# A change to a kernel

A Trainium2 kernel in raw Bass for eight cores. Each change is traced through the code before it is run; then its result is given, and at the end why.

## The inputs

From the reference program:

~~~python
kernel_name = 'mk_decoder_preln_d2_seqx_r4_8ad909'
~~~

The reference program's inputs, by name, type and shape, before any split over the cores:

~~~text
x: float32 [16, 128, 256]
ctx_1024: float32 [16, 128, 256]
mask_S2_ff1: float32 [128]
mask_BxS2_bk0: bool [16, 128]
L0_attn_Wq: float32 [256, 256]
L0_attn_Wk: float32 [256, 256]
L0_attn_Wv: float32 [256, 256]
L0_attn_Wo: float32 [256, 256]
L0_attn_bo: float32 [256]
L0_attn_rel_emb: float32 [17]
L0_xattn_Wq: float32 [256, 256]
L0_xattn_bq: float32 [256]
L0_xattn_Wk: float32 [256, 256]
L0_xattn_bk: float32 [256]
L0_xattn_Wv: float32 [256, 256]
L0_xattn_bv: float32 [256]
L0_xattn_Wo: float32 [256, 256]
L0_xattn_bo: float32 [256]
L0_ffn_gate_w: float32 [16, 256]
L0_ffn_w_gate_up: float32 [16, 256, 256]
L0_ffn_w_down: float32 [16, 128, 256]
L0_ffn_shared_w_gate: float32 [704, 256]
L0_ffn_shared_w_up: float32 [704, 256]
L0_ffn_shared_w_down: float32 [256, 704]
L0_ffn_shared_gate_w: float32 [1, 256]
L1_attn_Wq: float32 [256, 256]
L1_attn_Wk: float32 [256, 256]
L1_attn_Wv: float32 [512, 256]
L1_attn_Wg: float32 [512, 256]
L1_attn_Wgk1: float32 [32, 256]
L1_attn_Wgk2: float32 [256, 32]
L1_attn_bgk2: float32 [256]
L1_attn_Wout: float32 [256, 512]
L1_attn_rms_w: float32 [128]
L1_xattn_Wq: float32 [256, 256]
L1_xattn_bq: float32 [256]
L1_xattn_Wk: float32 [256, 256]
L1_xattn_bk: float32 [256]
L1_xattn_Wo: float32 [256, 256]
L1_xattn_bo: float32 [256]
L1_ffn_weight: float32 [256, 256]
L1_ffn_alpha: float32 [1]
L1_ffn_bias: float32 [256]
~~~

## The kernel

This version passes the check below. Parts that the changes do not touch are left out, as marked.

~~~python
from contextlib import ExitStack
import numpy as np
import concourse.bass as bass
from concourse import mybir
F32 = mybir.dt.float32
F32R = mybir.dt.float32r
I32 = mybir.dt.int32
U8 = mybir.dt.uint8
ALU = mybir.AluOpType
ACT = mybir.ActivationFunctionType
AX = mybir.AxisListType.X
NCORES = 8
P = 128
NSEQ = 16
T = NSEQ // NCORES
D = 256
# ... lines 17 to 23 left out
EPS = 1e-5
# ... lines 25 to 32 left out
H1 = 4
DV = 512
# ... lines 35 to 50 left out
N_CONST = _lay(CONST_AT, (("ident", P), ("hmask", HC), ("par", 2), ("means", 2 * P), ("trim", P), ("tri16", NE * NE), ("ones", P)))
# ... lines 52 to 68 left out
g_qk_ps g_qk g_gk_ps g_gk g_z_ps g_v_ps g_v g_g_ps g_gate g_abs g_min g_exp g_ln g_cum g_dq g_dk0 g_dk1 g_eq g_ek
g_qx g_kx g_a_ps g_at g_o_ps g_sq g_ss_ps g_ve g_rr g_wo g_y g_out_ps g_acc0 g_acc1 atz
# ... lines 71 to 78 left out
def build(nc, A, out):
    with ExitStack() as ctx:
        def sb(name, shape, dt=F32):
            return ctx.enter_context(nc.sbuf_tensor("on_chip_" + name, shape, dt))
        S = {n: ctx.enter_context(nc.semaphore(n)) for n in SEMS}
        PS = ctx.enter_context(nc.psum_tensor("PS", [P, 8, 512], F32))
# ... lines 85 to 112 left out
        l_wo = carve(late, 3072, DV // P, D)
# ... lines 114 to 123 left out
        ident, hmask, par, means, trim, ones = (const_of(n) for n in ("ident", "hmask", "par", "means", "trim", "ones"))
# ... lines 125 to 131 left out
        mhalf = sb("mhalf", [P, H1])
# ... lines 133 to 196 left out
        g_gate = slots(1536, DV)
        g_at = [part(base, 2, 2, P) for base in (5120, 7168)]
        g_sq = [part(base, H1, P) for base in (3072, 2048)]
        g_gk = [part(base, P) for base in (3584, 2560)]
        g_ss = [part(base, H1) for base in (3712, 2688)]
        g_rr = [part(base, H1) for base in (3720, 2696)]
# ... lines 203 to 270 left out
        def _(sp):
# ... lines 272 to 295 left out
            load(l_wo[:, :, :], "l_wo", "ld_gla")
# ... lines 297 to 308 left out
        def _(gp):
# ... lines 310 to 314 left out
            def bias(layer, t, what):
# ... lines 316 to 319 left out
                gp.tensor_tensor(X[:, t], X[:, t], row(what), ALU.add).then_inc(S["biased"], 1)
# ... lines 321 to 343 left out
            def keys_by_head(t, c):
                gp.wait_ge(S["x_k"], 1)
                gp.tensor_tensor(km[:, t, c * HC:(c + 1) * HC, :], over(kx[:, c, t, :], 1, HC), over(hmask, 2, P),
                                 ALU.mult).then_inc(S["km"], 1)
            def x_sum_low(t, q):
# ... lines 349 to 351 left out
                gp.tensor_tensor(scores_of(n, 2), pair[:, :, :, 0], pair[:, :, :, 1], ALU.add)\
                    .then_inc(S["x_sum_low"], 1)
            def x_levels(half):
                part = o2_part[:, half]
                gp.wait_ge(S["x_part"], half + 1)
                gp.tensor_tensor(part[:, :, 0], part[:, :, 0], part[:, :, 1], ALU.add).then_inc(S["x_ctx0"], 1)
                gp.wait_ge(S["x_ctx0"], 2 * half + 1)
                gp.tensor_tensor(cx[:, 0, half * P:(half + 1) * P].rearrange("p (h d) -> p h d", h=8), part[:, :, 0],
                                 part[:, :, 2], ALU.add).then_inc(S["x_ctx0"], 1)
# ... lines 361 to 425 left out
            def g_rms(t):
                gp.wait_ge(S["g_ve"], t + 1)
                gp.tensor_tensor(g_rr[t], g_ss[t], mhalf[:, :], ALU.pow).then_inc(S["g_rr"], 1)
# ... lines 429 to 446 left out
        def _(act):
# ... lines 448 to 682 left out
            def g_silu(t):
                act.wait_ge(S["g_g_ps"], t + 1)
                act.activation(g_gate[t], PS[:, t, :], ACT.Silu).then_inc(S["g_gate"], 1)
            def g_squares(t):
                for n in range(2):
                    act.wait_ge(S["g_o_ps"], 2 * t + n + 1)
                    if n:
                        act.wait_ge(S["g_y"], 2 * t + 1)
                    act.activation(g_sq[t][:, 2 * n:2 * n + 2], turned(t, n).rearrange("p (h t) -> p h t", h=2),
                                   ACT.Square).then_inc(S["g_sq"], 1)
# ... lines 693 to 737 left out
        def _(pe):
# ... lines 739 to 742 left out
            def keep_warm(n, bank=0, operand=ident):
                for _ in range(n):
                    pe.matmul(PS[:, bank, 0:P], operand, operand, start=True, stop=True)
# ... lines 746 to 910 left out
            keep_warm(16, 0, xq[:, 0, 0, :])
# ... lines 912 to 914 left out
            keep_warm(4, 0, xq[:, 0, 0, :])
# ... lines 916 to 998 left out
            keep_warm(6)
# ... lines 1000 to 1037 left out
                for t in range(T):
                    for i, (h, w) in enumerate(halves):
                        m = pe.matmul(down_sum(b, t), h[:, b % NW, t * P:(t + 1) * P], w[:, e % NDN],
                                      start=(i == 0), stop=(i == len(halves) - 1))
                m.then_inc(S["d_ps"], 1)
            pe.wait_ge(S["ln_T"], nth(L_E, T - 1))
            pe.wait_ge(S["ld_router"], DMA)
            pe.wait_ge(S["m_k"], 1)
            for t in range(T):
                m = product(PS[:, 4, t * (NE + 1):(t + 1) * (NE + 1)], lambda c: xnT[:, c, t, :],
                            lambda c: gwT[:, c, :])
            m.then_inc(S["r_ps"], 1)
            gate_up(0)
            gate_up(1)
            for b in range(NB):
                if b + 2 < NB:
                    gate_up(b + 2)
                if b == NS:
                    pe.wait_ge(S["logits"], 1)
                    pe.wait_ge(S["w_step"], 1)
                if b == 3:
                    pe.wait_ge(S["w_tot"], 1)
                    pe.wait_ge(S["m_k"], 1)
                    pe.matmul(PS[:, 5, 0:1], ones, f_stat[:, 0:1], start=True, stop=True).then_inc(S["w_mean"], 1)
                if plain(b):
                    plain_down(b)
                else:
                    down(b)
            def g_gk1(t):
                pe.wait_ge(S["ld_gla"], 6 * DMA)
                pe.wait_ge(S["ln_T"], nth(L_G, t))
                product(PS[0:LR, t, 0:P], lambda c: l_gk1[:, c, :], lambda c: xnT[:, c, t, :])\
                    .then_inc(S["g_gk_ps"], 1)
            def g_qks(t):
                pe.wait_ge(S["ld_gla"], 6 * DMA)
                pe.wait_ge(S["ln_T"], nth(L_G, t))
                for n, w in enumerate((l_wq, l_wk)):
                    for oc in range(DC):
                        m = product(PS[:, 6 + t, n * D + oc * P:n * D + (oc + 1) * P],
                                    lambda c: w[:, c, oc * P:(oc + 1) * P], lambda c: xnT[:, c, t, :])
                m.then_inc(S["g_qk_ps"], 1)
            def g_z(t):
                pe.wait_ge(S["g_gk"], t + 1)
                if t:
                    pe.wait_ge(S["m_kq"], 1)
                else:
                    pe.wait_ge(S["m_hide"], 3)
                for oc in range(DC):
                    m = pe.matmul(PS[:, 2 + t, oc * P:(oc + 1) * P], l_gk2[:, oc * P:(oc + 1) * P],
                                  g_gk[t][0:LR, :], start=True, stop=True)
                m.then_inc(S["g_z_ps"], 1)
            def g_values(t):
                pe.wait_ge(S["ld_gla"], 6 * DMA)
                pe.wait_ge(S["ln_T"], nth(L_G, t))
                product(PS[:, 4 + t, :], lambda c: xnT[:, c, t, :], lambda c: l_wv[:, c, :]).then_inc(S["g_v_ps"], 1)
            def g_gates(t):
                pe.wait_ge(S["g_gk"], t + 1)
                for h in range(H1):
                    m = product(PS[:, t, h * P:(h + 1) * P], lambda c: l_wg[:, c, h * P:(h + 1) * P],
                                lambda c: xnT[:, c, t, :])
                m.then_inc(S["g_g_ps"], 1)
            def g_scores(t):
                pe.wait_ge(S["g_qk"], t + 1)
                pe.wait_ge(S["g_kx"], t + 1)
                pe.wait_ge(S["g_qx"], t + 1)
                for n in range(NCB):
                    w = CB * (n + 1)
                    for c in range(DC):
                        o = (c * NCB + n) * 2 * CB
                        m = pe.matmul(PS[0:w, 6 + t, o:o + 2 * CB], k_block(t, n)[:, c, :],
                                      g_qx[t][:, c, n].rearrange("p r t -> p (r t)"), start=True, stop=True)
                m.then_inc(S["g_a_ps"], 1)
            def g_attend(t):
                pe.wait_ge(S["g_at"], t + 1)
                pe.wait_ge(S["g_v"], t + 1)
                pe.wait_ge(S["g_min"], t + 1)
                for h in range(H1):
                    m = pe.matmul(turned(t, h // 2)[:, (h % 2) * P:(h % 2 + 1) * P], g_v[t][:, h * P:(h + 1) * P],
                                  g_at[t][:, h % 2, h // 2, :], start=True, stop=True)
                    if h % 2:
# ... lines 1118 to 1139 stand in the diff
                    m = product(PS[:, 3, oc * D:(oc + 1) * D], lambda c: m_wq[:, c, oc * P:(oc + 1) * P],
                                lambda c: mkT[:, c].rearrange("p t k -> p (t k)"))
                m.then_inc(S["m_kq_ps"], 1)
            def m_bias():
                pe.wait_ge(S["m_hide"], 2)
                product(PS[:, 2, 0:D], lambda c: m_nbq[:, c, :], lambda c: mkT[:, c].rearrange("p t k -> p (t k)"))\
                    .then_inc(S["m_kb_ps"], 1)
            def m_scores(t):
                pe.wait_ge(S["m_kq"], 1)
                pe.wait_ge(S["ln_T"], nth(L_M, t))
                product(PS[:, 2 + t, 0:P], lambda c: xnT[:, c, t, :], lambda c: m_kq[:, c, t, :])\
                    .then_inc(S["m_s_ps"], 1)
            def m_turn(t):
                pe.wait_ge(S["m_exp"], t + 1)
                pe.transpose(PS[:, 4 + t, P:2 * P], m_e[t], ident).then_inc(S["m_pT_ps"], 1)
            def m_attend(t):
                pe.wait_ge(S["m_v"], 1)
                pe.wait_ge(S["m_pT"], t + 1)
                pe.matmul(PS[:, 6 + t, D:2 * D], m_pT[t], m_v[:, t, :], start=True, stop=True).then_inc(S["m_o_ps"], 1)
            def f_out(t):
                pe.wait_ge(S["w_step"], 5)
                pe.wait_ge(S["ln_T"], nth(L_F, t))
                product(PS[:, 2 + t, 0:D], lambda c: xnT[:, c, t, :], lambda c: f_w[:, c, :]).then_inc(S["f_out_ps"], 1)
            def gap_warm(n):
                pe.wait_ge(S["acc"], NE - 1)
                keep_warm(n, 5)
            m_fold()
            m_bias()
            gap_warm(5)
            ln_T(L_G,0)
            gap_warm(4)
            ln_T(L_G,1)
            g_qks(0)
            g_gk1(0)
            g_gk1(1)
            g_z(0)
            g_z(1)
            g_gates(0)
            g_gates(1)
            g_qks(1)
            g_values(0)
            g_values(1)
            g_scores(0)
            g_scores(1)
            g_attend(0)
# ... lines 1185 to 1193 stand in the diff
            m_scores(0)
            m_scores(1)
            m_turn(0)
            m_turn(1)
            m_attend(0)
            m_attend(1)
            keep_warm(1)
            keep_warm(2)
            keep_warm(1)
            keep_warm(0)
            ln_T(L_F,0)
            ln_T(L_F,1)
            f_out(0)
            f_out(1)
            keep_warm(2)
        @block.vector
        def _(dv):
            def ln_stats(layer, t):
                i = nth(layer, t) - 1
                if layer:
                    dv.wait_ge(S["x_done"], nth(layer - 1, t))
                dv.bn_stats(ln_st[:, i, :], X[:, t]).then_inc(S["ln_stats"], 1)
                dv.wait_ge(S["ln_stats"], i + 1)
                dv.bn_aggr(ln_mv[:, i, :], ln_st[:, i, :]).then_inc(S["ln_aggr"], 1)
                dv.wait_ge(S["ln_aggr"], i + 1)
                dv.tensor_scalar(ln_var[:, i:i + 1], ln_mv[:, i, 1:2], EPS, None, ALU.add).then_inc(S["ln_var"], 1)
            def ln_apply(layer, t):
                i = nth(layer, t) - 1
                dv.wait_ge(S["ln_rstd"], i + 1)
                dv.tensor_scalar(xn[:, t], X[:, t], ln_mv[:, i, 0:1], ln_rs[:, i:i + 1], ALU.subtract, ALU.mult)\
                    .then_inc(S["ln_xn"], 1)
            def norm(layer):
                for t in range(T):
                    ln_stats(layer, t)
                for t in range(T):
                    ln_apply(layer, t)
            def a_split(t):
                dv.wait_ge(S["ld_const"], 2 * DMA)
                dv.wait_ge(S["a_k_ps"], t + 1)
                dv.tensor_tensor(a_km[:, t], over(two(PS[:, 4 + t, 0:D]), 2, 2), over(over(par, 1, DC), 3, P), ALU.mult)\
                    .then_inc(S["a_kh"], 1)
            def a_lowest(t, g):
                dv.wait_ge(S["a_s_ps"], t + 1)
                dv.wait_ge(S["rel"], 1)
                for h in range(4 * g, 4 * g + 4):
                    k = dv.tensor_tensor_reduce(sc[:, t, h, :], a_score(t, h), nA[:, :], 1.0, -BIG, ALU.mult, ALU.max,
                                                top[:, t, h:h + 1])
                k.then_inc(S["a_top"], 1)
                if not by_pool(t, g):
                    dv.wait_ge(S["a_top"], t * 4 + g + 1)
                    dv.tensor_scalar(low[:, t, 4 * g:4 * g + 4], top[:, t, 4 * g:4 * g + 4], -float(HD) ** -0.5, None,
                                     ALU.mult).then_inc(S["a_low"], 1)
            def a_norm(t):
                dv.wait_ge(S["a_o_ps"], (t + 1) * 4)
                o = PS[:, own(t), 0:H0 * VW].rearrange("p (h d) -> p h d", h=H0)
                dv.reciprocal(o_inv[:, t].unsqueeze(2), o[:, :, HD:VW]).then_inc(S["a_inv"], 1)
                dv.wait_ge(S["a_inv"], t + 1)
                dv.tensor_tensor(cx[:, t].rearrange("p (h d) -> p h d", h=H0), o[:, :, 0:HD],
                                 over(o_inv[:, t], 2, HD), ALU.mult).then_inc(S["a_ctx"], 1)
            def a_add(t):
                dv.wait_ge(S["a_out_ps"], t + 1)
                dv.wait_ge(S["biased"], t + 1)
                dv.tensor_tensor(X[:, t], PS[:, own(t), D:2 * D], X[:, t], ALU.add).then_inc(S["x_done"], 1)
            def x_values():
                dv.wait_ge(S["filled"], 4)
                dv.wait_ge(S["vlow_filled"], 8)
                dv.wait_ge(S["ld_rows"], DMA)
                dv.wait_ge(S["x_v_ps"], 1)
                for t in range(T):
                    k = dv.tensor_tensor(vx[:, t, :, 0:HD], heads(PS[:, 2, t * D:(t + 1) * D]), heads(row("x_bv")),
                                         ALU.add)
                k.then_inc(S["x_v"], 1)
            def heads(ap):
                return ap.rearrange("p (h d) -> p h d", h=H0)
            def x_values_low():
                dv.wait_ge(S["vlow_filled"], 8)
                dv.wait_ge(S["x_vl_ps"], 1)
                for n, v in enumerate(vlow):
                    heads_at_once = 2 * (n + 1)
                    w = P // heads_at_once
                    means_of = PS[:, VL_BANK[n], :].rearrange("p (t g i d) -> p t g i d", t=T, g=H0 // heads_at_once,
# ... lines 1275 to 1279 left out
            def x_gate():
                dv.wait_ge(S["x_sig"], 2)
                dv.tensor_scalar(col("x_sm"), col("x_sm"), 1.0, None, ALU.add).then_inc(S["x_sigmoid"], 1)
# ... lines 1283 to 1285 left out
                dv.tensor_scalar(row("x_bo"), row("x_bo"), 2.0, col("x_sm"), ALU.mult, ALU.mult)\
                    .then_inc(S["x_bias"], 1)
            def x_pair(t, q):
# ... lines 1289 to 1293 left out
                dv.tensor_reduce(scores_of(n, 1), pair, AX, ALU.add).then_inc(S["x_sum"], 1)
# ... lines 1295 to 1306 left out
            def x_norm(t, half):
# ... lines 1308 to 1314 left out
                dv.tensor_tensor(o2_part[:, half], o[:, :, :, 0:HD], over(o2_inv[:, half], 3, HD), ALU.mult)\
# ... lines 1316 to 1319 left out
                dv.tensor_reduce(cx[:, t, half * P:(half + 1) * P].rearrange("p (h d) -> p h d", h=8),
                                 o2_part[:, half].rearrange("p h l d -> p h d l"), AX, ALU.add)\
                    .then_inc(S["x_ctx1"], 1)
            def x_add(t):
                dv.wait_ge(S["x_out_ps"], t + 1)
                dv.wait_ge(S["biased"], T + t + 1)
                dv.scalar_tensor_tensor(out=X[:, t], in0=PS[:, own(t), D:2 * D], scalar=col("x_sm"), in1=X[:, t],
                                        op0=ALU.mult, op1=ALU.add).then_inc(S["x_done"], 1)
# ... lines 1328 to 1397 left out
            def route():
# ... lines 1399 to 1410 left out
                for t in range(T):
                    k = dv.tensor_tensor(cmq[:, t], cmq[:, t], tri16, ALU.mult)
# ... lines 1413 to 1415 left out
                dv.tensor_tensor(cmp.rearrange("p a b c -> p (a b c)"), cmp.rearrange("p a b c -> p (a b c)"),
                                 cmq.rearrange("p a b c -> p (a b c)"), ALU.add).then_inc(S["ranked"], 1)
                yield
                dv.wait_ge(S["ranked"], T + 2)
                dv.tensor_reduce(rank[:, :, :], cmp, AX, ALU.add).then_inc(S["ranked"], 1)
# ... lines 1421 to 1423 left out
                dv.scalar_tensor_tensor(out=comb[:, :, 0:NE], in0=rank[:, :, :], scalar=2.0, in1=lg_exp[:, :, :],
                                        op0=ALU.is_lt, op1=ALU.mult).then_inc(S["selected"], 1)
                dv.wait_ge(S["expg"], 1)
                dv.tensor_scalar(comb[:, :, NE:NE + 1], comb[:, :, NE:NE + 1], 1.0, None, ALU.add)\
                    .then_inc(S["selected"], 1)
                dv.wait_ge(S["selected"], 1)
                dv.tensor_reduce(wsum[:, :], comb[:, :, 0:NE], AX, ALU.add).then_inc(S["selected"], 1)
# ... lines 1431 to 1436 left out
                dv.tensor_tensor(comb[:, :, 0:NE], comb[:, :, 0:NE], over(wsum[:, :], 2, NE), ALU.mult)\
                    .then_inc(S["comb"], 1)
                yield
            def ternary_step():
                dv.wait_ge(S["ld_m"], DMA)
                dv.tensor_reduce(f_stat[:, 0:1], f_w.rearrange("p c n -> p (c n)"), AX, ALU.add,
                                 apply_absolute_value=True).then_inc(S["w_tot"], 1)
            def ternary_limits():
                dv.wait_ge(S["w_mean"], 1)
                dv.tensor_scalar(f_stat[:, 1:2], PS[:, 5, 0:1], 1.0 / (D * D), 0.7, ALU.mult, ALU.mult)\
                    .then_inc(S["w_step"], 1)
                dv.wait_ge(S["w_step"], 1)
                dv.tensor_scalar(f_stat[:, 2:3], f_stat[:, 1:2], -1.0, None, ALU.mult).then_inc(S["w_step"], 1)
            def ternary():
# ... lines 1451 to 1457 left out
                dv.tensor_scalar(fw, fw, col("f_alpha"), None, ALU.mult).then_inc(S["w_step"], 1)
            def prepare():
                dv.wait_ge(S["ld_gla"], 6 * DMA)
                dv.tensor_scalar(l_wo[:, :, :], l_wo[:, :, :], col("l_rms"), None, ALU.mult).then_inc(S["g_wo"], 1)
                yield
                dv.tensor_scalar(m_hide.rearrange("p t k -> p (t k)"), pad4[:, :].bitcast(U8), BIG, None, ALU.mult)\
                    .then_inc(S["m_hide"], 1)
                for c in range(DC):
                    k = dv.tensor_scalar(m_nbq[:, c, :], ones, col("m_bq", c), -1.0, ALU.mult, ALU.mult)
                k.then_inc(S["m_hide"], 1)
                yield
            def e_hidden(b):
# ... lines 1470 to 1477 left out
                dv.tensor_tensor(hh[0:n, b % NH, :], ups, sg[up, b % NU, :], ALU.mult).then_inc(S["hh"], 1)
# ... lines 1479 to 1482 left out
            def e_add(b):
# ... lines 1484 to 1487 left out
                    dv.wait_ge(S["acc"], b - first)
                for t in range(T):
                    e = b - NS
                    ps = PS[:, 6 + t, 0:D] if b in (first, NB - 1) else PS[:, 4 + e % 2, t * D:(t + 1) * D]
                    w = NE if b == first else e
                    k = dv.scalar_tensor_tensor(out=X[:, t], in0=ps, scalar=comb[:, t, w:w + 1], in1=X[:, t],
                                                op0=ALU.mult, op1=ALU.add)
                    if b == NB - 1:
                        k.then_inc(S["x_done"], 1)
                if b < NB - 1:
                    k.then_inc(S["acc"], 1)
            dv.wait_ge(S["r_ps"], 1)
            dv.tensor_copy(lg[:, :, :], PS[:, 4, 0:T * (NE + 1)].rearrange("p (t e) -> p t e", t=T))\
                .then_inc(S["logits"], 1)
            routing, preparing = route(), prepare()
            next(routing)
            for b in range(NB):
                e_hidden(b)
                if b > NS:
                    e_add(b - 2)
                if b < NS:
                    next(routing)
                if b == NS - 1:
                    next(routing)
                if b in (NS + 3, NS + 5):
                    next(preparing)
                if not plain(b):
                    e_hidden_low(b)
                if b == 1:
                    ternary_step()
                if b == 4:
                    ternary_limits()
            e_add(NB - 2)
            e_add(NB - 1)
            def g_min(t):
                dv.wait_ge(S["g_abs"], t + 1)
                for c in range(DC):
                    k = dv.tensor_scalar(g_zb[t][:, c, :], PS[:, 2 + t, c * P:(c + 1) * P], col("l_bgk", c), 0.0,
                                         ALU.add, ALU.min)
                k.then_inc(S["g_min"], 1)
            def g_sums(t):
                dv.wait_ge(S["g_min"], t + 1)
                dv.wait_ge(S["g_ln"], t + 1)
                for c in range(DC):
                    k = dv.tensor_tensor_scan(g_t1[t][:, c, :], g_zb[t][:, c, :], g_t1[t][:, c, :], 0.0, ALU.add,
                                              ALU.subtract)
                k.then_inc(S["g_cum"], 1)
            def g_dq(t):
                cum = g_t1[t].rearrange("p c (n t) -> p c n t", n=NCB)
                dv.wait_ge(S["g_cum"], t + 1)
                dv.tensor_tensor(g_zb[t].rearrange("p c (n t) -> p c n t", n=NCB), cum,
                                 over(cum[:, :, :, CB // 2 - 1], 3, CB), ALU.subtract).then_inc(S["g_dq"], 1)
            def g_dk(t):
                key_decay(dv, t)
            def g_queries(t):
                dv.wait_ge(S["atz"], 2 * t + 2)
                dv.wait_ge(S["g_eq"], t + 1)
                dv.wait_ge(S["g_qk"], t + 1)
                for par in range(2):
                    r = slice(par * P // 2, (par + 1) * P // 2)
                    k = dv.scalar_tensor_tensor(
                        out=g_qx[t][r, :, :, par, :],
                        in0=g_qk[t][r, 0:DC, :].rearrange("p c (n t) -> p c n t", n=NCB),
                        scalar=float(D // H1) ** -0.5,
                        in1=g_zb[t][r].rearrange("p c (n t) -> p c n t", n=NCB), op0=ALU.mult, op1=ALU.mult)
                k.then_inc(S["g_qx"], 1)
            def g_keys(t):
                dv.wait_ge(S["g_qk"], t + 1)
                dv.wait_ge(S["g_ek"], t + 1)
                for n in range(NCB):
                    k = dv.tensor_tensor(k_block(t, n), k_block(t, n), g_qk[t][:, DC:2 * DC, 0:CB * (n + 1)], ALU.mult)
                k.then_inc(S["g_kx"], 1)
            def attended(t):
                dv.wait_ge(S["g_a_ps"], t + 1)
                for n in range(NCB):
                    w, t0 = CB * (n + 1), CB * n
                    blocks = PS[0:w, 6 + t, :].rearrange("p (c n r t) -> p c n r t", c=DC, n=NCB, r=2)
                    k = dv.copy_predicated(
                        g_at[t][0:w, :, :, t0:t0 + CB].rearrange("p r c t -> p c r t"),
                        over(over(trim[0:w, t0:t0 + CB], 1, 2), 1, DC).bitcast(I32), blocks[:, :, n])
# ... lines 1568 to 1574 stand in the diff
                for n in (1, 0):
                    if n == 0:
                        dv.wait_ge(S["g_sq"], 2 * t + 1)
                    gate = g_gate[t][:, n * D:(n + 1) * D]
                    dv.tensor_tensor(gate, turned(t, n), gate, ALU.mult).then_inc(S["g_y"], 1)
            def g_add(t, i):
                h = (i + 2) % H1
                dv.wait_ge(S["g_rr"], t + 1)
                dv.wait_ge(S["g_out_ps"], 2 * t + i // 2 + 1)
                if i:
                    dv.wait_ge(S[f"g_acc{t}"], i)
                dv.scalar_tensor_tensor(
                    out=X[:, t], in0=PS[:, (0 if h >= 2 else 6) + t, (h % 2) * D:(h % 2 + 1) * D],
                    scalar=g_rr[t][:, h:h + 1], in1=X[:, t], op0=ALU.mult, op1=ALU.add)\
                    .then_inc(S[f"g_acc{t}" if i < H1 - 1 else "x_done"], 1)
            def m_hidden():
                dv.wait_ge(S["m_hide"], 1)
                dv.wait_ge(S["m_kb_ps"], 1)
                hide = m_hide.rearrange("p t k -> p (t k)")
                dv.tensor_tensor(hide, PS[:, 2, 0:D], hide, ALU.add).then_inc(S["m_hide"], 1)
            def m_lowest(t):
                dv.wait_ge(S["m_hide"], 3)
                dv.wait_ge(S["m_s_ps"], t + 1)
                dv.tensor_tensor_reduce(m_s[t], PS[:, 2 + t, 0:P], m_hide[:, t], 1.0, BIG, ALU.add, ALU.min,
                                        m_low[:, t:t + 1]).then_inc(S["m_low"], 1)
            def m_norm(t):
                dv.wait_ge(S["m_exp"], t + 1)
                dv.reciprocal(m_inv[:, t:t + 1], m_sum[:, t:t + 1]).then_inc(S["m_inv"], 1)
            def m_add(t):
                dv.wait_ge(S["biased"], 2 * T + t + 1)
                dv.wait_ge(S["m_inv"], t + 1)
                dv.wait_ge(S["m_o_ps"], t + 1)
                dv.scalar_tensor_tensor(out=X[:, t], in0=PS[:, 6 + t, D:2 * D], scalar=m_inv[:, t:t + 1], in1=X[:, t],
                                        op0=ALU.mult, op1=ALU.add).then_inc(S["x_done"], 1)
            def f_center(t):
                i = nth(L_F, t) - 1
                dv.wait_ge(S["ln_aggr"], i + 1)
                dv.tensor_scalar(xn[:, t], X[:, t], ln_mv[:, i, 0:1], None, ALU.subtract).then_inc(S["ln_xn"], 1)
            def f_add(t):
                i = nth(L_F, t) - 1
                dv.wait_ge(S["ln_rstd"], i + 1)
                dv.wait_ge(S["biased"], 3 * T + t + 1)
                dv.wait_ge(S["f_out_ps"], t + 1)
                dv.scalar_tensor_tensor(out=X[:, t], in0=PS[:, 2 + t, 0:D], scalar=ln_rs[:, i:i + 1], in1=X[:, t],
                                        op0=ALU.mult, op1=ALU.add).then_inc(S["x_done"], 1)
            ln_stats(L_G,0)
            ln_stats(L_G,1)
            ln_apply(L_G,0)
            ln_apply(L_G,1)
            m_hidden()
            ternary()
            g_min(0)
            g_sums(0)
            g_dq(0)
            g_min(1)
            g_dk(0)
            g_sums(1)
            g_dq(1)
            g_queries(0)
            g_keys(0)
            g_keys(1)
            g_queries(1)
            attended(0)
            attended(1)
            gated(0)
            gated(1)
            mean_square(0)
            g_add(0,0)
            g_add(0,1)
            g_add(0,2)
            mean_square(1)
            g_add(0,3)
            ln_stats(L_M,0)
            g_add(1,0)
            g_add(1,1)
            g_add(1,2)
            g_add(1,3)
            ln_apply(L_M,0)
            ln_stats(L_M,1)
            ln_apply(L_M,1)
# ... lines 1655 to 1666 left out
def constants():
    p, k = np.arange(P)[:, None], np.arange(P)[None, :]
    e = np.arange(NE)
    pieces = {
# ... lines 1671 to 1676 left out
        "ones": np.ones((P, P)),
# ... lines 1678 to 1681 left out
def kernel(**inputs):
# ... lines 1683 to 1704 left out
    shared = {
# ... lines 1706 to 1719 left out
        "l_wo": in_rows(a["L1_attn_Wout"].T),
# ... lines 1721 to 1724 left out
    for core in range(NCORES):
# ... lines 1726 to 1740 left out
~~~

## The check

Each version is built for the chip and then run in the instruction-level simulator with its race detector on. The run must end, and the outputs must be finite and agree with the reference within bounds. A version can fail by a data race, a semaphore race, a deadlock, NaN or inf, wrong values, a read of memory that it has not written, or a refusal by the build. The simulator fills memory that was never written with NaN and refuses most reads of bytes that still belong to an earlier tile.

## Change 1, to the kernel above

~~~diff
--- before.py
+++ after.py
@@ -1118,22 +1118,19 @@
                         m.then_inc(S["g_o_ps"], 1)
             def g_sum(t):
                 pe.wait_ge(S["g_sq"], 2 * t + 2)
-                if t:
-                    pe.wait_ge(S["g_ve"], t)
                 for h in range(H1):
-                    m = pe.matmul(PS[:, 5, t * H1 + h:t * H1 + h + 1], g_sq[t][:, h, :], ones[:, 0:1], start=True,
+                    m = pe.matmul(PS[:, 4 + t, 2 * D - H1 + h:2 * D - H1 + h + 1], g_sq[t][:, h, :], ones[:, 0:1], start=True,
                                   stop=True)
                 m.then_inc(S["g_ss_ps"], 1)
-            def g_out(t):
+            def g_out(t, n):
                 pe.wait_ge(S["g_wo"], 1)
-                for n in (1, 0):
-                    pe.wait_ge(S["g_y"], 2 * t + 2 - n)
-                    if n == 0:
-                        pe.wait_ge(S["g_sq"], 2 * t + 2)
-                    for h in (2 * n, 2 * n + 1):
-                        m = pe.matmul(PS[:, (0 if n else 6) + t, (h % 2) * D:(h % 2 + 1) * D],
-                                      g_gate[t][:, h * P:(h + 1) * P], l_wo[:, h, :], start=True, stop=True)
-                    m.then_inc(S["g_out_ps"], 1)
+                pe.wait_ge(S["g_y"], 2 * t + 2 - n)
+                if n == 0:
+                    pe.wait_ge(S["g_sq"], 2 * t + 2)
+                for h in (2 * n, 2 * n + 1):
+                    m = pe.matmul(PS[:, (0 if n else 6) + t, (h % 2) * D:(h % 2 + 1) * D],
+                                  g_gate[t][:, h * P:(h + 1) * P], l_wo[:, h, :], start=True, stop=True)
+                m.then_inc(S["g_out_ps"], 1)
             def m_fold():
                 pe.wait_ge(S["m_k"], 1)
                 for oc in range(DC):
@@ -1185,9 +1182,11 @@
             keep_warm(0)
             g_attend(1)
             g_sum(0)
-            g_out(0)
+            g_out(0,1)
+            g_out(0,0)
             g_sum(1)
-            g_out(1)
+            g_out(1,1)
+            g_out(1,0)
             keep_warm(14,4)
             ln_T(L_M,0)
             ln_T(L_M,1)
@@ -1568,7 +1567,7 @@
                 k.then_inc(S["g_at"], 1)
             def mean_square(t):
                 dv.wait_ge(S["g_ss_ps"], t + 1)
-                dv.tensor_scalar(g_ss[t], PS[:, 5, t * H1:(t + 1) * H1], 1.0 / P, EPS, ALU.mult, ALU.add).then_inc(S["g_ve"], 1)
+                dv.tensor_scalar(g_ss[t], PS[:, 4 + t, 2 * D - H1:2 * D], 1.0 / P, EPS, ALU.mult, ALU.add).then_inc(S["g_ve"], 1)
             def gated(t):
                 dv.wait_ge(S["g_o_ps"], 2 * t + 2)
                 dv.wait_ge(S["g_gate"], t + 1)
~~~

### Trace

1. The diff, hunk by hunk.
- `g_sum(t)`: the wait `g_ve >= t` for t=1 is removed. The output moves from bank 5, columns `t*H1+h`, to bank 4+t, columns 508 to 511.
- `g_out`: the loop over n becomes a parameter. Waits, banks (0+t and 6+t) and the increment are textually kept.
- Call list on TensorE: `g_out(0,1)`, `g_out(0,0)`, `g_sum(1)`, `g_out(1,1)`, `g_out(1,0)`.
- `mean_square(t)`: the read moves from bank 5, columns t*4 to t*4+3, to bank 4+t, columns 508 to 511.

2. Indices. With D=256 and H1=4, `2 * D - H1 + h` runs 508, 509, 510, 511. The read `2 * D - H1:2 * D` is 508:512. The end 512 is the end of one 2 KiB fp32 bank. For t=0 the bank is 4 and for t=1 it is 5, so both sides name the same four words. The shape [128, 4] matches `g_ss[t]`.

3. Operands. Each matmul has stationary `g_sq[t][:, h, :]`, 128 wide, and moving `ones[:, 0:1]`, as before. VectorE has one PSUM input and an SBUF output. Each column gets its own `start=True` matmul. The Trainium skill's PSUM page says a first matmul clears bits over the bank and not data, so columns 508 to 510 survive the next clear; nothing accumulates. This closes.

4. `g_out` counting. The old order per t was n=1, then n=0. The new calls are (0,1), (0,0), (1,1), (1,0). `g_out_ps` goes 1, 2, 3, 4. `g_add(0,0)` waits 1 and has h=2, bank 0; `g_add(0,2)` waits 2, h=0, bank 6; `g_add(1,0)` waits 3; `g_add(1,2)` waits 4. The waits on `g_y` are 1, 2, 3, 4, as before. `g_wo` is waited on in each call and is only ever raised. No difference in meaning, so this closes.

5. Does `g_sum(t)` overwrite values still needed in bank 4+t? `g_values(t)` filled the whole bank, columns 0 to 511. `g_attend(t)` carries `pe.wait_ge(S["g_v"], t + 1)` and stands before `g_sum(t)` on the same queue: `g_attend(0)` and `g_attend(1)` both come before `g_sum(0)`. The line that raises `g_v` is left out; by its name and this wait it marks the copy into `g_v[t]`, which the attend matmul reads. The values are then out of PSUM.

6. Does `turned(t, n)` share bank 4+t? Its definition is left out. At `g_sq >= 2t+2` both squares are done, and the second required `g_y >= 2t+1`, so the n=1 multiply is done too. The multiply for n=0 may still be reading `turned(t, 0)`. If that lay in bank 4+t there would be a second overlap. The hints are the `g_min` wait in `g_attend`, which frees bank 2+t, and the `g_sq` wait in `g_out` for n=0 before writing 6+t. They suggest banks 2+t and 6+t. This stays undecided and carries no weight in the verdict.

7. What did the removed wait protect? In the old code `g_sum(1)` wrote bank 5, columns 4 to 7, while `mean_square(0)` read bank 5, columns 0 to 3. `g_ve >= 1` kept the two engines apart in one bank. Now `g_sum(1)` writes bank 5 and `mean_square(0)` reads bank 4, so that pair needs no wait.

8. The same wait was also the only printed edge from `mean_square(0)` to later TensorE work at this point. What next writes bank 4 on TensorE? After `g_out(1,0)` comes `keep_warm(14,4)`: `pe.matmul(PS[:, bank, 0:P], ...)` fourteen times into bank 4, columns 0 to 127, all 128 partitions, with no wait. Before the diff no statistic lay in bank 4. Now `mean_square(0)` reads bank 4, columns 508 to 511.

9. Is that read ordered before the warm matmuls? VectorE runs `gated(0)`, `gated(1)`, `mean_square(0)`. Apart from `g_wo`, raised long before in `prepare`, the TensorE waits from `g_sum(1)` to `keep_warm(14,4)` are:
- `g_sum(1)`: `g_sq >= 4`. The last square waits `g_y >= 3`, raised within `gated(1)`.
- `g_out(1,1)`: `g_y >= 3`.
- `g_out(1,0)`: `g_y >= 4`, raised by the last multiply of `gated(1)`, and `g_sq >= 4`.

Every one of these is satisfied by work at or before the end of `gated(1)`. `mean_square(0)` comes after `gated(1)` and raises only `g_ve`, on which TensorE no longer waits. The chain g_ve → g_rr → g_add → layer norm reaches TensorE only at `ln_T(L_M,0)`, behind the warm matmuls. So nothing orders the read.

10. Do disjoint columns save it? The PSUM page states that two engines on one bank and quadrant at once collide even on disjoint columns, and a colliding read mostly returns wrong data. The read covers all four quadrants and so does the write. In likely timing, two 256-column matmuls of `g_out(1,0)` stand between `g_y`=4 and the warm matmuls, and `mean_square(0)` is four columns wide and needs only `g_ss_ps` 1. It would usually finish first. That is timing, not an edge.

11. `mean_square(1)` reads bank 5 after `g_ss_ps` 2. The next printed TensorE write of bank 5 is `m_turn(1)`, which waits `m_exp >= 2`. That follows scores of the next layer norm, whose input needs all of `g_add(1, ...)` and so `g_rr` 2 and `g_ve` 2. Ordered. The earlier `gap_warm` writes of bank 5 precede `g_values(1)` on the same queue. For bank 4, `m_turn(0)` is likewise late enough.

12. Deadlock: one wait was removed and none added, and the call order is unchanged, so no new cycle arises. The written words are read only after `g_ss_ps`, so there is no unwritten read.

13. Weighing: counts, columns and output order agree. The one fault that follows from printed lines is bank 4, where `mean_square(0)` on VectorE and `keep_warm(14,4)` on TensorE have lost every ordering edge. It is a disjoint-column bank conflict, so a detector that looks only at actual overlap in time could let it through. The forecast is a race report on that bank, with a real chance of a pass.

Verdict before the run: it fails with a data race (chance of passing: 36 in 100).

### Result

The version failed with a data race.

~~~text
PsumBankConflict: PSUM bank conflict (core 0): PE WRITE(PS) and the earlier DVE READ(PS) both use PSUM bank 4, partitions 0-31, and nothing orders them: the earlier instruction is DVE instruction #311 and engine PE is only synchronized with DVE instructions through #310.
Prior Instruction I-2585 : DVE TensorScalarPtr wait:S[g_ss_ps]>=1 out=[dt.float32@on_chip_work_set+3712:[[12288, 128], [1, 4]]] in=[dt.float32@PS_set+2556:[[4096, 128], [1, 4]], 0.0078125, 0.00001] op0=AluOpType.mult reverse0=False op1=AluOpType.add reverse1=False apply_transpose=False is_tensor_scalar_addr=False is_scalar_tensor_tensor=False is_tensor_tensor_scan=False negate_second_output=False  update:S[g_ve]++1
Current Instruction I-1964 :  PE Matmult out=[dt.float32@PS_set+2048:[[4096, 128], [1, 128]]] in=[dt.float32@on_chip_const_set:[[906, 128], [1, 128]], dt.float32@on_chip_const_set:[[906, 128], [1, 128]]] start_tensor_calc=True stop_tensor_calc=True tile_size=(128, 128) tile_position=(0, 0) 
~~~

## Trying a fix

Steps 8 to 10 found it: the DVE read at PS+2556 (bank 4, word 508) is `mean_square(0)`, #311, and the PE write at PS+2048 is `keep_warm(14,4)`, synchronized only through #310. One `g_ve` wait before the warm matmuls supplies the edge and leaves `g_sum(1)` free.

~~~diff
--- before.py
+++ after.py
@@ -1188,4 +1188,5 @@
             g_out(1,1)
             g_out(1,0)
+            pe.wait_ge(S["g_ve"], 1)
             keep_warm(14,4)
             ln_T(L_M,0)
~~~

The read that raises `g_ve` to 1 now precedes all fourteen bank 4 writes. It needs only `g_ss_ps` 1, raised by `g_sum(0)` earlier on the tensor queue, so no cycle appears; the second increment of `g_ve` follows the counted one on the same engine. Bank 5 is next written in `m_turn(1)`, behind the whole chain. The left-out definition of `turned` is the remaining risk, a small one, since `g_sum(0)` ran unreported. Chance of passing: 93 in 100.

The patched version passed the check.

The run confirms that the one wait removes the reported conflict and that no other is reported; it was not run on a chip. The patch cures the fault. It gives up the overlap of the warm matmuls with `mean_square(0)`, while `g_sum(1)` and both `g_out(1, n)` calls stay free of `g_ve`. That bank 5 is next written in `m_turn(1)` holds for printed lines only, since `ln_T` is left out.

## Why change 1 failed

The deciding rule, from the Trainium skill's PSUM page, goes by bank and partition quadrant, so disjoint columns need an order too. Before the change the read was in bank 5, apart from the bank 4 warm matmuls, and `pe.wait_ge(S["g_ve"], t)` held `g_sum(1)`, and with it every later tensor instruction, until `mean_square(0)` was done. The change took away both protections. On a chip an overlap raises `PSUM_COLLISION` and can corrupt the statistic; whether it overlaps is timing, not run.

The trace in hindsight. The forecast was right, and for the reported cause. Steps 8 and 9 decided it. Step 13's doubt, a detector that looks "only at actual overlap in time", is settled: the checker objects to missing order, on disjoint columns. Step 5 rested on the unseen line that raises `g_v`. Step 6 guessed at the banks of `turned`, whose definition is left out; the pass of the patched version shows no conflict there in the simulator. Step 11 did not see the banks of `ln_T`. Step 12 is wrong that no wait was added: `g_out` now waits on `g_wo` in each of four calls instead of two, so two waits are added. They are harmless, because the first call already waited for the same count and nothing lowers it. No second fault appeared.

To carry over. When a PSUM result moves to another bank, or a wait near one is dropped, list every access by another engine to that bank in the same partition quadrants, throwaway warm-up matmuls included. For each, find what orders it before or after the result's write and its read, whatever the columns. A wait also orders everything later on its queue, not only the instruction that it stands before.
